# A change to a kernel

A Trainium2 kernel in raw Bass. Each change is traced through the code before it is run; then its result is given, and at the end why.

## The inputs

From the reference program:

~~~python
kernel_name = 'mk_seq_preln_d1_jaxref_r4_f49497'
_drawn_inputs = setup_inputs
def setup_inputs(seed: int=0):
    np.random.seed(seed)
    _w = jnp.asarray
    def _L0_attn_setup():
        import jax, jax.numpy as jnp
        import numpy as np
        D_MODEL = 512
        GN_EPS = 1e-05
        key = jax.random.key(seed)
        ks = jax.random.split(key, 6)
        B, T, D = (4, 512, D_MODEL)
        s = 1.0 / np.sqrt(D)
        return {'x': jax.random.normal(ks[0], (B, T, D), dtype=jnp.float32), 'Wr': jax.random.normal(ks[1], (D, D), dtype=jnp.float32) * s, 'Wk': jax.random.normal(ks[2], (D, D), dtype=jnp.float32) * s, 'Wv': jax.random.normal(ks[3], (D, D), dtype=jnp.float32) * s, 'Wo': jax.random.normal(ks[4], (D, D), dtype=jnp.float32) * s, 'decay': jnp.ones((D,), dtype=jnp.float32) * 0.99, 'gn_weight': jnp.ones((D,), dtype=jnp.float32), 'gn_bias': jnp.zeros((D,), dtype=jnp.float32)}
    _L0_attn_in = _L0_attn_setup()
    def _L0_ffn_setup():
        import jax, jax.numpy as jnp
        import numpy as np
        E = 64
        K = 4
        H = 512
        I = 384
        C = 64
        B, S = (1, 512)
        key = jax.random.key(seed)
        ks = jax.random.split(key, 8)
        sh = 1.0 / np.sqrt(H).astype(np.float32)
        si = 1.0 / np.sqrt(I).astype(np.float32)
        return {'x': jax.random.normal(ks[0], (B, S, H), jnp.float32), 'w_router': jax.random.normal(ks[1], (E, H), jnp.float32) * sh, 'w_gate': jax.random.normal(ks[2], (E, H, I), jnp.float32) * sh, 'w_up': jax.random.normal(ks[3], (E, H, I), jnp.float32) * sh, 'w_down': jax.random.normal(ks[4], (E, I, H), jnp.float32) * si, 'w_sh_gate': jax.random.normal(ks[5], (H, I), jnp.float32) * sh, 'w_sh_up': jax.random.normal(ks[6], (H, I), jnp.float32) * sh, 'w_sh_down': jax.random.normal(ks[7], (I, H), jnp.float32) * si}
    _L0_ffn_in = _L0_ffn_setup()
    _d = {'L0_attn_x': _L0_attn_in['x'], 'L0_attn_Wr': _L0_attn_in['Wr'], 'L0_attn_Wk': _L0_attn_in['Wk'], 'L0_attn_Wv': _L0_attn_in['Wv'], 'L0_attn_Wo': _L0_attn_in['Wo'], 'L0_attn_decay': _L0_attn_in['decay'], 'L0_attn_gn_weight': _L0_attn_in['gn_weight'], 'L0_attn_gn_bias': _L0_attn_in['gn_bias'], 'L0_ffn_w_router': _L0_ffn_in['w_router'], 'L0_ffn_w_gate': _L0_ffn_in['w_gate'], 'L0_ffn_w_up': _L0_ffn_in['w_up'], 'L0_ffn_w_down': _L0_ffn_in['w_down'], 'L0_ffn_w_sh_gate': _L0_ffn_in['w_sh_gate'], 'L0_ffn_w_sh_up': _L0_ffn_in['w_sh_up'], 'L0_ffn_w_sh_down': _L0_ffn_in['w_sh_down']}
    _x0 = _d['L0_attn_x']
    _d['L0_attn_x'] = jax.random.normal(jax.random.fold_in(jax.random.key(seed), 1), (2, 1024, 512), dtype=_x0.dtype)
    del _x0
    return _d
def setup_inputs(seed=0):
    import zlib
    import numpy as np
    out = dict(_drawn_inputs(seed))
    spreads = {'L0_attn_decay': (0.9900000095367432, 0.2),
     'L0_attn_gn_weight': (1.0, 0.2),
     'L0_attn_gn_bias': (0.0, 0.1)}
    factors = {}
    for name, (base, spread) in spreads.items():
        noise = np.random.default_rng([zlib.crc32(name.encode()), seed]).standard_normal(out[name].shape)
        drawn = base * np.exp(spread * noise) if base else spread * noise
        out[name] = jnp.asarray(drawn.astype(out[name].dtype))
    for name, factor in factors.items():
        out[name] = (out[name] * factor).astype(out[name].dtype)
    return out
~~~

## The kernel

This version passes the check below. Parts that the changes do not touch are left out, as marked.

~~~python
from contextlib import ExitStack
import concourse.bass as bass
from concourse import mybir
F32 = mybir.dt.float32
F32R = mybir.dt.float32r
U32 = mybir.dt.uint32
I32 = mybir.dt.int32
BF16 = mybir.dt.bfloat16
ALU = mybir.AluOpType
ACT = mybir.ActivationFunctionType
AX = mybir.AxisListType
P = 128
SEQS, T, D = 2, 1024, 512
TOKENS = SEQS * T
KC = D // P
TILES = T // P
HALF = 512
STEPS = KC * T // HALF
E, TOPK, I, C = 64, 4, 384, 64
IC = I // P
ROW = D + E
# ... lines 22 to 26 left out
W = KC * I
SLOTS = 3
PIECES = 2
FILL = 2 * PIECES * 16
# ... lines 31 to 36 stand in the diff
    xt_dram = nc.dram_tensor("xt_dram", [TOKENS // P, P, D], F32, kind="Internal").ap()
    with ExitStack() as ctx:
        def sem(name):
            return ctx.enter_context(nc.semaphore(name))
        def sem2(name):
            return [sem(f"{name}{u}") for u in range(2)]
        bank = [ctx.enter_context(nc.psum_tensor(f"bank{i}", [P, 512], F32)) for i in range(8)]
        ps_r, ps_k, ps_v, ps_t = bank[0:2], bank[2:4], bank[4:6], bank[6:8]
        ps_y, ps_l, ps_mean = [ps_r[0], ps_v[0], ps_r[1], ps_v[1]], ps_k, ps_k[1]
        ps_g, ps_u, ps_xt, ps_ht, ps_d = bank[0:2], bank[2:4], bank[4], bank[5], bank[6:8]
        ps_tok = ps_ht[:, I:I + P]
        start = (nc.sbuf_base + 63) // 64 * 64
        top = [start]
        def room(size):
            at = top[0]
            top[0] += size
            return at
        def tile(name, shape, dt=F32, at=None):
            size = 4
            for n in shape[1:]:
                size *= n
            return nc.alloc_sbuf_tensor_at(name, shape, dt, offset=room((size + 31) // 32 * 32) if at is None else at)
# ... lines 59 to 68 left out
        wo_at = room(2 * KC * D * 4)
# ... lines 70 to 76 left out
        RING = 4
        ring = [tile(f"ring{i}", [P, D], at=ring_at + i * 2048) for i in range(RING)]
        assert ring_at + RING * 2048 <= top[0]
        xhi_at = room(4 * K4)
        x_hi = tile("x_hi", [P, KC, T], F32R, at=xhi_at)
        scale_at, inv_at, out_at = room(4 * K4), room(4 * K4), room(8 * K4)
        scale, inv = tile("scale", [P, KC, T], at=scale_at), tile("inv", [P, KC, T], at=inv_at)
        out_hi, out_lo = (tile(f"out_{n}", [P, KC, T], F32R, at=out_at + i * 4 * K4) for i, n in enumerate(("hi", "lo")))
        raw = [tile(f"{n}_raw", [P, KC, D], at=out_at + i * 2 * K4) for i, n in enumerate(("wr", "wv", "wk", "wo"))]
        rx_at, vx_at, st_at = room(K4), room(K4), room(K4)
        r_sb = [tile(f"r_sb{u}", [P, HALF], at=rx_at + u * 2048) for u in range(2)]
        v_sb = [tile(f"v_sb{u}", [P, HALF], at=vx_at + u * 2048) for u in range(2)]
        state = [tile(f"state{u}", [P, HALF], at=st_at + u * 2048) for u in range(2)]
        carry = tile("carry", [P, KC])
        row = tile("row", [P, D], at=st_at)
        pos_i = tile("pos_i", [P, T], I32, at=st_at)
        xin_at, xn_at, xw_at = room(K4), room(K4), room(K4)
        xin = [tile(f"xin{u}", [P, D], at=xin_at + u * 2048) for u in range(2)]
        xn = [tile(f"xn{u}", [P, D], at=xn_at + u * 2048) for u in range(2)]
        kv = tile("kv", [P, HALF], at=xw_at)
        x2_second = tile("x2_second", [P, TILES, D], at=inv_at)
        x2 = [ring[n % RING] for n in range(TILES)] + [x2_second[:, n, :] for n in range(TILES)]
        xw_spots = [xw_at, xw_at + 2048, vx_at, vx_at + 2048]
# ... lines 100 to 106 stand in the diff
        rstd = [tile(f"rstd{u}", [P, 1]) for u in range(4)]
        neg_mean = [tile(f"neg_mean{u}", [P, 1]) for u in range(4)]
        shift = [tile(f"shift{u}", [P, 1]) for u in range(4)]
# ... lines 110 to 116 left out
        mask = tile("mask", [P, TILES, E], BF16, at=xn_at)
        wgt = tile("wgt", [P, TILES, E], at=xn_at + 2048)
# ... lines 119 to 121 left out
        cand = tile("cand", [E, 2 * C], at=xin_at + 1024)
        slots = tile("slots", [E, C], at=xin_at + 512)
        bump = tile("bump", [E, C], at=xin_at + 768)
        tok2 = tile("tok2", [E, 2, C], at=xin_at)
# ... lines 126 to 132 left out
        arena_end = top[0]
        top[0] = xhi_at
        sh_sb = tile("sh_sb", [P, 3, W])
# ... lines 136 to 151 stand in the diff
        xg = [[tile(f"xg{r}{u}", [P, ROW], at=wo_at + (2 * r + u) * ROW * 4) for u in range(2)] for r in range(3)]
        assert 6 * ROW * 4 <= 2 * KC * D * 4
        ctx.enter_context(nc.sbuf_tensor("arena", [P, (arena_end - nc.sbuf_base + 3) // 4], F32))
# ... lines 155 to 158 left out
        def down(r, u, e):
            return slot(r, u)[:, e, 2, :].rearrange("p (c n) -> p c n", c=IC)
        sh_gu = [sh_sb[:, w, :].rearrange("p (c n) -> p c n", c=KC) for w in range(2)]
        sh_dn = sh_sb[:, 2, :].rearrange("p (c n) -> p c n", c=IC)
        def fill_matrix(eng, j, r, u, k):
            for e in range(2):
                src = (w_gate, w_up, w_down)[k][bass.ds(j * 4 + (u * 2 + e), 1)].rearrange("a (p c) n -> (a p) (c n)", p=P)
                for h in range(PIECES):
                    cols = slice(h * W // PIECES, (h + 1) * W // PIECES)
                    eng.dma_start(slot(r, u)[:, e, k, cols], src[:, cols]).then_inc(w_full[(2 * r + u) % SLOTS][k], 16)
# ... lines 169 to 177 stand in the diff
        dec_in, vectors_in = sem("dec_in"), sem("vectors_in")
        raw_in = [sem(f"raw_in{i}") for i in range(4)]
        router_in = sem("router_in")
# ... lines 181 to 200 left out
        dve_seq = sem("dve_seq")
# ... lines 202 to 208 left out
        y_ready = sem("y_ready")
        x2_done, xw_ready = sem("x2_done"), sem("xw_ready")
        xw_turned, xwT_ready = sem("xw_turned"), sem("xwT_ready")
        logit_ready, logit_copied = sem("logit_ready"), sem("logit_copied")
        x2_stored, xw_stored, xwT_stored = ([sem(f"{n}{i}") for i in range(4)] for n in ("x2_stored", "xw_stored", "xwT_stored"))
# ... lines 214 to 219 stand in the diff
        tok_ready, tok_turned, idx_ready = sem("tok_ready"), sem("tok_turned"), sem("idx_ready")
        w_full = [[sem(f"w_full{s}_{k}") for k in range(3)] for s in range(SLOTS)]
# ... lines 222 to 224 left out
        g_ready, u_ready, sg_ready, gu_ready, gu_turned, guT_ready, d_ready = (
            [sem(f"{n}{u}") for u in range(3)]
            for n in ("g_ready", "u_ready", "sg_ready", "gu_ready", "gu_turned", "guT_ready", "d_ready"))
        y_out, ym_ready, yS_ready = sem2("y_out"), sem2("ym_ready"), sem("yS_ready")
# ... lines 229 to 231 left out
        added = sem("added")
# ... lines 233 to 243 left out
        class Steps:
            def __init__(self, eng, s):
                self.eng, self.s, self.base, self.n = eng, s, 0, 0
            def then(self, ins, apart=False):
                self.n += 1
                ins.then_inc(self.s, 1)
# ... lines 250 to 256 left out
        def _(sp):
            def load_x(n, place):
                dst, full, _ = place(n)
                sp.dma_start(dst[:, :], x[n * P:(n + 1) * P, :]).then_inc(full, 16)
            def wait(s, v):
                need(sp, s, v)
                if not isinstance(v, int):
                    sp.nop(nofuse=True)
            def load_matrix(j, r, u, k):
# ... lines 266 to 272 stand in the diff
                load_x(n, xin_place)
            sp.dma_start(dec[:, 0, :], decay.rearrange("(p c) -> p c", c=KC)).then_inc(dec_in, 16)
            for n in range(2, 4):
                load_x(n, xin_place)
            for i, w in enumerate((wr, wv, wk)):
                sp.dma_start(raw[i][:, :, :], w.rearrange("(p c) n -> p c n", c=KC)).then_inc(raw_in[i], 16)
            sp.dma_start(gnw_sb[:, :], gn_w.rearrange("(p c) -> p c", c=KC)).then_inc(vectors_in, 16)
            sp.dma_start(gnb_sb[:, :], gn_b.rearrange("(p c) -> p c", c=KC)).then_inc(vectors_in, 16)
            sp.dma_start(raw[3][:, :, :], wo.rearrange("(p c) n -> p c n", c=KC)).then_inc(raw_in[3], 16)
            for n in range(4, 6):
                load_x(n, xin_place)
            sp.dma_start(router_sb[:, :, :], w_router.rearrange("(p c) n -> p c n", c=KC)).then_inc(router_in, 16)
            for n in range(6, TILES + 2):
                sp.wait_ge(xn_ready, n - 6 + 1 if n < TILES else n - TILES + 5)
                load_x(n, xin_place)
            sp.wait_ge(xn_ready, TILES)
            for n in range(RING):
                load_x(n, xc_place)
            for n in range(RING, TILES):
                sp.wait_ge(xn_ready, TILES + n - RING + 1)
                load_x(TILES + n - 2, xin_place)
                sp.wait_ge(x2_stored[n % RING], 16)
                sp.wait_ge(xw_ready, n - RING + 1)
                load_x(n, xc_place)
            for n in range(2 * TILES - 2, 2 * TILES):
                sp.wait_ge(xn_ready, n - 1)
                load_x(n, xin_place)
            sp.wait_ge(vscaled, 2 * STEPS)
            for n in range(TILES, 2 * TILES, 2):
                sp.dma_start(x2_second[:, n - TILES:n - TILES + 2, :],
                             x[n * P:(n + 2) * P, :].rearrange("(a p) m -> p a m", p=P)).then_inc(xc_place(n)[1], 16)
            sp.wait_ge(k_ready, 2 * STEPS)
            sp.wait_ge(out_done, 2 * STEPS)
            for k in range(3):
                load_matrix(0, 0, 0, k)
            for k, w in enumerate((sh_gate, sh_up, sh_down)):
                sp.dma_start(sh_sb[:, k, :], w.rearrange("(p c) n -> p (c n)", p=P)).then_inc(sh_full, 16)
# ... lines 310 to 337 stand in the diff
            for j in range(SHARED - 1, GROUPS):
                group(j, j % 3, last=j == GROUPS - 1, shared=j + 1 < SHARED)
        @block.gpsimd
        def _(pool):
# ... lines 342 to 360 left out
            for i in (0, 2):
                for c in range(KC):
                    if c == 0:
                        pool.wait_ge(hi_ready, i + 1)
                    ins = pool.tensor_tensor(w_lo[i][:, c, :], raw[i][:, c, :], w_hi[i][:, c, :].bitcast(F32), ALU.subtract)
                ins.then_inc(lo_ready, 1)
# ... lines 367 to 383 left out
            def add_row(n):
# ... lines 385 to 388 left out
                pool.tensor_tensor(x2[n][:, :], x2[n][:, :], row[:, :], ALU.add).then_inc(xrow_done, 1)
# ... lines 390 to 449 left out
            def gather(j, r, u):
                need(pool, xg_turned[u], j - 2)
                need(pool, wcol_ready[u], j - 2)
                seq.then(pool.tensor_copy(gidx[r][u][:, :], pair_idx[:, bass.ds(j * 2 + u, 1)]), apart=True)
                pool.indirect_dma_start(out=xg[r][u][:, :], out_offset=None, in_=xw_dram[:, :],
                                        in_offset=bass.IndirectOffsetOnAxis(ap=gidx[r][u][:, :], axis=0),
                                        ).then_inc(xg_full[r][u], 16)
            def add_group(j, thirds, r):
# ... lines 458 to 490 stand in the diff
            add_group(1, 0, 1)
            before = seq.n
            with pool.Fori(0, (GROUPS - 4) // 3) as i:
                seq.loop(i, 6, before)
                for n in range(3):
                    for u in range(2):
                        gather(i * 3 + (n + 4), (n + 4) % 3, u)
# ... lines 498 to 501 left out
            pool.wait_ge(added, landed(GROUPS - 1, (GROUPS - 1) // 3, (GROUPS - 1) % 3, 1))
        @block.scalar
        def _(act):
# ... lines 505 to 512 left out
            def step(s):
# ... lines 514 to 517 left out
                if s == STEPS:
                    act.wait_ge(logit_ready, TILES)
                    for i in range(4):
                        act.wait_ge(xwT_stored[i], 16 * TILES // 4)
# ... lines 522 to 524 left out
                if s == STEPS:
                    act.wait_ge(xw_turned, TILES)
                    for i in range(4):
                        act.wait_ge(xw_stored[i], 16 * TILES // 4)
                act.activation(v_sb[u][:, :], ps_v[u][:, :], ACT.Copy).then_inc(vcopy_done, 1)
            def out_high(s):
# ... lines 531 to 535 left out
                if s == STEPS:
                    act.wait_ge(y_ready, TILES)
# ... lines 538 to 543 left out
                               bias=shift[u][:, :]).then_inc(xn_ready, 1)
            def turned_xw(n):
                b = n // TILES
# ... lines 547 to 564 stand in the diff
            def exponentials(b):
                act.wait_ge(diff_ready, 2 * (b + 1))
                act.activation(wgt[:, :, :], wgt[:, :, :], ACT.Exp).then_inc(exp_done, 1)
# ... lines 568 to 603 left out
                for n in turned_after(s):
                    turned_x(n)
            out_high(STEPS - 1)
# ... lines 607 to 613 stand in the diff
                    turned_x(TILES + 1 + i)
                if i + 2 < TILES:
                    norm_x(TILES + 2 + i, 3 + 2 * i)
            for s in range(STEPS, 2 * STEPS):
                step(s)
                if s > STEPS:
                    out_high(s - 1)
# ... lines 621 to 636 stand in the diff
                act.activation(xT[u][:, :, :], ps_xt[:, :].rearrange("p (c t) -> p c t", c=KC),
                               ACT.Copy).then_inc(xT_ready[u], 1)
            def silu(j, n, u):
                act.wait_ge(g_ready[n], j + 1)
                need(act, gu_ready[n], j)
                act.activation(sg[n][:, :], ps_g[u][:, 0:I], ACT.Silu).then_inc(sg_ready[n], 1)
            def shared_out(t, place):
                act.wait_ge(d_ready[2], t + 1)
                act.activation(yS[:, place, :], ps_d[1][:, :], ACT.Copy).then_inc(yS_ready, 1)
            def group(j, thirds, r, left=LEAD):
                last, shared = left == 0, left >= LEAD
                def pair_out(u):
                    act.wait_ge(d_ready[u], j + 1)
                    need(act, m_ready[u], j)
                    act.activation(y[u][:, :], ps_d[0][:, :], ACT.Copy).then_inc(y_out[u], 1)
                    if left > u:
                        fill_matrix(act, j + 1 + u, (r + 1 + u) % 3, 1 - u, 2)
                if shared:
# ... lines 655 to 662 stand in the diff
                    turned_tokens(j + 1, 0)
                silu(j, 1, 0)
# ... lines 665 to 673 stand in the diff
                act.activation(guT[2][:, :, :], ps_xt[:, 0:I].rearrange("p (c t) -> p c t", c=IC),
                               ACT.Copy).then_inc(guT_ready[2], 1)
# ... lines 676 to 687 stand in the diff
                group(j, 0, j)
            with act.Fori(0, (SHARED - 4) // 3) as i:
                for n in range(3):
                    group(i * 3 + (n + 3), i + 1, n)
            for j in range(SHARED - 1, GROUPS):
                group(j, j // 3, j % 3, left=GROUPS - 1 - j)
        @block.vector
        def _(dve):
            seq = Steps(dve, dve_seq)
            norms = [0, 0]
            def give_variance(var):
                dve.tensor_scalar(var_eps[norms[0] % 4][:, :], var, LN_EPS, None, ALU.add).then_inc(var_ready, 1)
# ... lines 700 to 722 left out
            def x_low(n):
# ... lines 724 to 728 left out
                for k in range(KC):
                    t = slice(i * P, (i + 1) * P)
                    ins = dve.tensor_tensor(x_lo[k][:, t], ps_t[bank_n][:, k * P:(k + 1) * P],
                                            x_hi[:, k, t].bitcast(F32), ALU.subtract)
                ins.then_inc(xlo_ready, 1)
# ... lines 734 to 755 left out
            def partition_variance(b):
# ... lines 757 to 760 left out
                dve.scalar_tensor_tensor(out=gtmp[:, 2:3], in0=gtmp[:, 1:2], scalar=gtmp[:, 1:2], in1=gmv[:, 1:2],
                                         op0=ALU.mult, op1=ALU.add).then_inc(gpart_ready, 1)
# ... lines 763 to 772 left out
            def residual(n):
                dve.wait_ge(y_ready, n + 1)
                dve.wait_ge(xrow_done, n + 1)
                dve.scalar_tensor_tensor(out=x2[n][:, :], in0=ps_y[n % 4][:, :], scalar=grstd[:, :], in1=x2[n][:, :],
                                         op0=ALU.mult, op1=ALU.add).then_inc(x2_done, 1)
                dve.wait_ge(x2_done, n + 1)
                row_stats(x2[n])
            def second_norm(n):
                if 4 <= n < TILES:
                    dve.wait_ge(xw_turned, n - 3)
                    dve.wait_ge(xw_stored[n % 4], 16)
                normalise(x2[n], xw[n]).then_inc(xw_ready, 1)
# ... lines 785 to 787 left out
            def pick(b, h):
                tiles = slice(h * TILES // 2, (h + 1) * TILES // 2)
                dve.wait_ge(logit_copied, b * TILES + tiles.stop)
# ... lines 791 to 797 left out
                dve.tensor_tensor(wgt[:, tiles, :], logits[:, tiles, 0:E],
                                  top8[:, tiles, 0:1].to_broadcast([P, TILES // 2, E]), ALU.subtract).then_inc(diff_ready, 1)
# ... lines 800 to 804 left out
                dve.tensor_scalar(mask[:, tiles, :], logits[:, tiles, 0:E], TAKEN, None, ALU.is_equal).then_inc(mask_ready, 1)
                seq.then(dve.memset(logits[:, tiles, E:], SENTINEL))
            def make_keys(b):
                dve.wait_ge(mask_turned, 2 * (b + 1))
                dve.scalar_tensor_tensor(out=key[:, 0:HALF], in0=ps_t[0][:, :], scalar=MEMBER, in1=ramp[:, :],
                                         op0=ALU.mult, op1=ALU.add).then_inc(keys_made, 1)
                dve.wait_ge(keys_made, b + 1)
            def best_rounds(b, rounds):
                keys = key[:, 0:HALF + b * C]
                for k in rounds:
                    found = best[:, 8 * k:8 * k + 8]
                    if k < C // 8 - 1:
                        seq.then(dve.max(found, keys))
                        seq.then(dve.match_replace(keys, found, keys, -1.0))
                    else:
                        dve.max(found, keys).then_inc(best_ready, 1)
                        dve.wait_ge(best_ready, b + 1)
# ... lines 822 to 849 left out
            for c in range(KC):
                ins = dve.tensor_tensor(w_lo[1][:, c, :], raw[1][:, c, :], w_hi[1][:, c, :].bitcast(F32), ALU.subtract)
            ins.then_inc(v_lo_ready, 1)
# ... lines 853 to 925 left out
            def gated(j, n, u):
                dve.wait_ge(sg_ready[n], j + 1)
                dve.wait_ge(u_ready[n], j + 1)
                need(dve, gu_turned[n], j)
                dve.tensor_tensor(gu[n][:, :], sg[n][:, :], ps_u[u][:, 0:I], ALU.mult).then_inc(gu_ready[n], 1)
            def turn_copy(j, n, src):
                dve.wait_ge(gu_turned[n], j + 1)
                need(dve, d_ready[n], j)
                dve.tensor_copy(guT[n][:, :, :], src[:, 0:I].rearrange("p (c t) -> p c t", c=IC)).then_inc(guT_ready[n], 1)
# ... lines 935 to 944 left out
            pick(1, 1)
            make_keys(1)
# ... lines 947 to 955 stand in the diff
            seq.then(dve.tensor_tensor(slots[:, :], slots[:, :], bump[:, :], ALU.subtract))
            for h in range(2):
                dve.tensor_scalar(tok2[:, h, :], slots[:, :], -1.0, float(TOKENS), ALU.mult, ALU.add).then_inc(tok_ready, 1)
            dve.wait_ge(tok_turned, 1)
            dve.tensor_copy(pair_idx[0:C, :], chunk(ps_g[0][0:C, 0:E], 0, 2)).then_inc(idx_ready, 1)
            dve.tensor_copy(pair_idx[C:P, :], chunk(ps_g[0][C:P, 0:E], 1, 2)).then_inc(idx_ready, 1)
            dve.tensor_copy(pair_tok[0:C, :], chunk(ps_g[0][0:C, 0:E], 0, 2)).then_inc(pair_tok_ready, 1)
# ... lines 963 to 969 stand in the diff
                    dve.wait_ge(added, landed_before(j, thirds, r, u))
                dve.tensor_copy(ym[u][:, :], ps_d[0][:, :]).then_inc(ym_ready[u], 1)
            def same_tokens(j, r, u):
# ... lines 973 to 975 left out
                dve.scalar_tensor_tensor(out=midx[r][u][:, :], in0=twice[:, :], scalar=float(TOKENS), in1=tok_col[u][:, :],
                                         op0=ALU.mult, op1=ALU.add).then_inc(midx_ready[u], 1)
# ... lines 978 to 980 left out
            def group(j, thirds, r, shared=True, first=False):
                for u in range(2):
                    dve.tensor_copy(tok_col[u][:, :], pair_tok[:, bass.ds(j * 2 + u, 1)]).then_inc(tok_col_ready[u], 1)
                    dve.wait_ge(xg_full[r][u], thirds * 16 + 16)
                    dve.tensor_copy(wcol[r][u][0:C, :], xg[r][u][0:C, bass.ds(j * 4 + (D + 2 * u), 1)])
                    dve.tensor_copy(wcol[r][u][C:P, :], xg[r][u][C:P, bass.ds(j * 4 + (D + 2 * u + 1), 1)]).then_inc(wcol_ready[u], 1)
                dve.wait_ge(tok_col_ready[0], j + 1)
                same_tokens(j, r, 0)
                if shared:
                    gated(j + LEAD, 2, 1)
                if not first:
                    merged_out(j - 1, thirds - (r == 0), (r + 2) % 3, 1)
                gated(j, 0, 0)
                if shared:
                    turn_copy(j + LEAD, 2, ps_xt)
                turn_copy(j, 0, ps_ht)
                dve.wait_ge(tok_col_ready[1], j + 1)
                same_tokens(j, r, 1)
                merged_out(j, thirds, r, 0)
                gated(j, 1, 0)
                turn_copy(j, 1, ps_ht)
# ... lines 1002 to 1015 left out
        def _(pe):
            def turn_x(n):
# ... lines 1018 to 1020 left out
                for c in range(KC):
                    ins = pe.transpose(ps_t[bank_n][:, c * P:(c + 1) * P], chunk(xn[n % 2][:, :], c), ident[:, :])
                ins.then_inc(xn_turned, 1)
            def output_rows():
                pe.wait_ge(vectors_in, 16 * 2)
                pe.wait_ge(raw_in[3], 16)
                for ps, vector in ((ps_v[1], gnw_sb), (ps_k[1], gnb_sb)):
                    for c in range(KC):
                        ins = pe.matmul(ps[:, :], vector[:, c:c + 1].to_broadcast([P, P]), raw[3][:, c, :],
                                        start=(c == 0), stop=(c == KC - 1))
                    ins.then_inc(rows_ready, 1)
            def step(s):
# ... lines 1033 to 1039 left out
                for i, (ps, free, ready) in enumerate(((ps_r, sig_done, r_ready), (ps_v, vcopy_done, v_ready),
# ... lines 1041 to 1050 left out
                    for n, (w, xp) in enumerate(parts):
                        ins = pe.matmul(ps[u][:, :], w, xp, start=(n == 0), stop=(n == len(parts) - 1))
                    ins.then_inc(ready, 1)
# ... lines 1054 to 1057 left out
            def project(n):
# ... lines 1059 to 1069 left out
                for m, (o, w) in enumerate(parts):
                    ins = pe.matmul(ps_y[n % 4][:, :], o, w, start=(m == 0), stop=(m == len(parts) - 1))
                ins.then_inc(y_ready, 1)
            def turn_xw(n):
# ... lines 1074 to 1082 left out
                for c in range(KC):
                    ins = pe.transpose(ps_t[bank_n][:, c * P:(c + 1) * P], chunk(xw[n][:, :], c), ident[:, :])
                ins.then_inc(xw_turned, 1)
            def router(n):
# ... lines 1087 to 1091 left out
                for c in range(KC):
                    ins = pe.matmul(ps_l[n % 2][:, 0:E], xwT[n][:, c, :], router_sb[:, c, :],
                                    start=(c == 0), stop=(c == KC - 1))
                ins.then_inc(logit_ready, 1)
            def turn_masks(b, h):
# ... lines 1097 to 1100 left out
                for i in range(TILES // 2):
                    ins = pe.matmul(ps_t[0][h * E:(h + 1) * E, i * P:(i + 1) * P], mask[:, h * (TILES // 2) + i, :],
                                    ident_half[:, :], start=True, stop=True)
                ins.then_inc(mask_turned, 1)
            def move_best(b):
                pe.wait_ge(best_ready, b + 1)
                pe.matmul((ps_t[1], ps_u[0])[b][0:E, 0:C], ident[:, E:P], best[:, :], start=True, stop=True).then_inc(best_moved, 1)
# ... lines 1108 to 1138 left out
            for s in range(STEPS, 2 * STEPS):
# ... lines 1140 to 1143 left out
                if s == STEPS + 4:
                    move_best(0)
            first_projections(1)
            for i in range(TILES, 2 * TILES):
                if i + 4 < 2 * TILES:
                    project(i + 4)
                turn_xw(i)
# ... lines 1151 to 1160 stand in the diff
                ins.then_inc(ready, 1)
            def turn_shared(t):
                pe.wait_ge(gu_ready[2], t + 1)
                if isinstance(t, int) and t < LEAD:
                    need(pe, guT_ready[2], t)
                for c in range(IC):
                    ins = pe.transpose(ps_xt[:, c * P:(c + 1) * P], chunk(gu[2][:, :], c, IC), ident[:, :])
                ins.then_inc(gu_turned[2], 1)
            def down_shared(t):
                pe.wait_ge(guT_ready[2], t + 1)
                need(pe, yS_ready, t)
                for c in range(IC):
                    ins = pe.matmul(ps_d[1][:, :], guT[2][:, c, :], sh_dn[:, c, :],
                                    start=(c == 0), stop=(c == IC - 1))
                ins.then_inc(d_ready[2], 1)
            def turn_tokens(j, thirds, r, u, shared_done):
                pe.wait_ge(xg_full[r][u], thirds * 16 + 16)
                if u == 0:
                    pe.wait_ge(guT_ready[2], shared_done)
                    need(pe, xT_ready[1], j)
                else:
                    pe.wait_ge(xT_ready[0], j + 1)
                for c in range(KC):
                    ins = pe.transpose(ps_xt[:, c * P:(c + 1) * P], chunk(xg[r][u][:, 0:D], c), ident[:, :])
# ... lines 1185 to 1203 stand in the diff
            pe.wait_ge(idx_ready, 2)
            pe.wait_ge(pair_tok_ready, 3)
            def turn_tokens_of_pair(j, u):
                pe.wait_ge(tok_col_ready[u], j + 1)
                need(pe, same_ready[1 - u], j + u)
                pe.matmul(ps_tok[:, :], tok_col[u][:, :].to_broadcast([P, P]), ident[:, :],
                          start=True, stop=True).then_inc(tok_row_ready[u], 1)
            def merge_pair(j, u):
                pe.wait_ge(same_ready[u], j + 1)
                pe.wait_ge(y_out[u], j + 1)
                pe.matmul(ps_d[0][:, :], same[u][:, :], y[u][:, :], start=True, stop=True).then_inc(m_ready[u], 1)
            def group(j, thirds, r, last=False, shared=True, first=False):
                shared_done = j + (LEAD + 1) if shared else SHARED + LEAD
                def weights_in(u, k):
                    pe.wait_ge(w_full[(2 * r + u) % SLOTS][k], thirds * (2 * FILL) + FILL * ((2 * r + u) // SLOTS + 1))
                def gate_and_up(u):
                    pe.wait_ge(xT_ready[u], j + 1)
                    for w, (ps, ready) in enumerate(((ps_g[0], g_ready[u]), (ps_u[0], u_ready[u]))):
                        weights_in(u, w)
                        need(pe, (sg_ready, gu_ready)[w][1 - u], j + u)
                        for c in range(KC):
                            for e in range(2):
                                ins = pe.matmul(ps[e * C:(e + 1) * C, 0:I], xT[u][:, c, e * C:(e + 1) * C],
                                                gate_up(r, u, e, w)[:, c, :], start=(c == 0), stop=(c == KC - 1))
                        ins.then_inc(ready, 1)
                def turn_gated(n):
                    pe.wait_ge(gu_ready[n], j + 1)
                    if n == 0:
                        need(pe, guT_ready[1], j)
                    else:
                        pe.wait_ge(guT_ready[0], j + 1)
                    for c in range(IC):
                        ins = pe.transpose(ps_ht[:, c * P:(c + 1) * P], chunk(gu[n][:, :], c, IC), ident[:, :])
                    ins.then_inc(gu_turned[n], 1)
                def down_pair(u):
                    pe.wait_ge(guT_ready[u], j + 1)
                    weights_in(u, 2)
                    need(pe, ym_ready[1 - u], j + u)
                    for c in range(IC):
                        for e in range(2):
                            ins = pe.matmul(ps_d[0][e * C:(e + 1) * C, :], guT[u][:, c, e * C:(e + 1) * C],
                                            down(r, u, e)[:, c, :], start=(c == 0), stop=(c == IC - 1))
                    ins.then_inc(d_ready[u], 1)
# ... lines 1247 to 1253 stand in the diff
                if not shared:
                    merge_pair(j - 1, 1)
                if shared:
                    pe.wait_ge(xT_ready[1], j + 1)
                    turn_shared(j + LEAD)
                turn_gated(0)
                if shared:
                    down_shared(j + LEAD)
                down_pair(0)
                turn_tokens_of_pair(j, 1)
                if not last:
                    turn_tokens(j + 1, thirds + (r + 1) // 3, (r + 1) % 3, 0, shared_done)
                merge_pair(j, 0)
                gate_and_up(1)
                if not last:
                    turn_tokens(j + 1, thirds + (r + 1) // 3, (r + 1) % 3, 1, shared_done)
                turn_gated(1)
                down_pair(1)
            for u in range(2):
                turn_tokens(0, 0, 0, u, LEAD)
# ... lines 1274 to 1306 left out
~~~

## The check

Each version is built for the chip and then run in the instruction-level simulator with its race detector on. The run must end, and the outputs must be finite and agree with the reference within bounds. A version can fail by a data race, a semaphore race, a deadlock, NaN or inf, wrong values, a read of memory that it has not written, or a refusal by the build. The simulator fills memory that was never written with NaN and refuses most reads of bytes that still belong to an earlier tile.

## Change 1, to the kernel above

~~~diff
--- before.py
+++ after.py
@@ -31,6 +31,7 @@
 ADD = 16
 LEAD = 3
 SHARED = TOKENS // P - LEAD
+LATE = TOKENS // P - LEAD
 def moe_block(nc, x, wr, wk, wv, wo, decay, gn_w, gn_b, w_router, w_gate, w_up, w_down,
               sh_gate, sh_up, sh_down, out):
     xw_dram = nc.dram_tensor("xw_dram", [TOKENS, ROW], F32, kind="Internal").ap()
@@ -100,7 +101,8 @@
         xw_ring = [tile(f"xw_ring{i}", [P, D], at=a) for i, a in enumerate(xw_spots)]
         xw = [xw_ring[n % 4] for n in range(TILES)] + [tile(f"xw{n}", [P, D], at=(xin_at if n < 2 else scale_at) + n * 2048) for n in range(TILES)]
         xwT_ring = [tile(f"xwT{i}", [P, KC, P], at=a) for i, a in enumerate((rx_at, rx_at + 2048, vx_at, vx_at + 2048))]
-        xwT = [xwT_ring[n % 2] for n in range(TILES)] + [xwT_ring[n % 4] for n in range(TILES)]
+        xwT_late = [tile(f"xwT_late{i}", [P, KC, P], at=wo_at + (2 + i) * ROW * 4) for i in range(4)]
+        xwT = [xwT_ring[n % 2] for n in range(TILES)] + xwT_ring + xwT_late
         stats = tile("stats", [P, 6])
         mv = [tile(f"mv{u}", [P, 2]) for u in range(4)]
         var_eps = [tile(f"var_eps{u}", [P, 1]) for u in range(4)]
@@ -136,16 +138,16 @@
         xT = [tile(f"xT{u}", [P, KC, P]) for u in range(2)]
         xS = [tile(f"xS{r}", [P, KC, P], at=wo_at + 6 * ROW * 4 + r * 2048) for r in range(3)]
         assert 6 * ROW * 4 + 3 * 2048 <= 2 * KC * D * 4 + 2 * D * 4
-        sg = [tile(f"sg{n}", [P, I]) for n in range(3)]
-        gu = [tile(f"gu{n}", [P, I]) for n in range(3)]
-        guT = [tile(f"guT{n}", [P, IC, P]) for n in range(3)]
+        sg, gu = ([tile(f"{name}{n}", [P, I], at=None if n < 2 else xw_at + i * I * 4) for n in range(3)]
+                  for i, name in enumerate(("sg", "gu")))
+        guT = [tile(f"guT{n}", [P, IC, P], at=None if n < 2 else st_at + 2048) for n in range(3)]
         y = [tile(f"y{u}", [P, D]) for u in range(2)]
         ym = [tile(f"ym{u}", [P, D]) for u in range(2)]
         same = [tile(f"same{u}", [P, P]) for u in range(2)]
         shared_tok = tile("shared_tok", [P, C])
         yS = tile("yS", [P, 3, D], at=vx_at)
         assert st_at == vx_at + K4
-        assert top[0] <= out_at
+        assert top[0] <= inv_at + (LATE - TILES) * 2048
         w_at.append(out_at)
         assert out_at + 2 * 3 * W * 4 <= vx_at
         w_sb = [tile(f"w_sb{n}", [P, 2, 3, W], at=a) for n, a in enumerate(w_at)]
@@ -169,9 +171,11 @@
         def chunk(ap, c, n=KC):
             return ap.rearrange("p (m c) -> p c m", c=n)[:, c, :]
         def landed(j, thirds, r, u):
-            return (j * 2 + (thirds + (2 if u == 0 else 3 + (r == 2)))) * ADD
+            return (j * 2 + (thirds + (1 if u == 0 else 2 + (r == 2)))) * ADD
         def landed_before(j, thirds, r, u):
             return landed(j - 1, thirds - (r == 0), (r + 2) % 3, u)
+        def turned_stores(i):
+            return 16 * len(range(i, LATE, 4))
         def need(eng, s, v):
             if not isinstance(v, int) or v > 0:
                 eng.wait_ge(s, v)
@@ -214,6 +218,7 @@
         mask_ready, diff_ready, wgt_ready = sem("mask_ready"), sem("diff_ready"), sem("wgt_ready")
         exp_done = sem("exp_done")
         wgt_stored = sem("wgt_stored")
+        late_stored = sem("late_stored")
         masked, sums_ready = sem("masked"), sem("sums_ready")
         mask_turned, keys_made = sem("mask_turned"), sem("keys_made")
         best_ready, best_moved = sem("best_ready"), sem("best_moved")
@@ -266,7 +271,8 @@
                 wait((g_ready, u_ready, d_ready)[k][1 - u], j - 1 + u)
                 fill_matrix(sp, j, r, u, k)
             def load_shared_tile(t, r):
-                wait(u_ready[2], t - 2)
+                if not isinstance(t, int) or t >= 3:
+                    wait(u_ready[2], t + (LEAD - 2))
                 sp.dma_start(xS[r][:, :, :].rearrange("p c t -> p (c t)"),
                              xt_dram[bass.ds(t, 1)].rearrange("a p n -> (a p) n")).then_inc(xS_full[r], 16)
             for n in range(2):
@@ -310,28 +316,28 @@
             for k in range(3):
                 load_matrix(0, 0, 1, k)
             sp.wait_ge(y_ready, 2 * TILES)
+            for k in range(2):
+                load_matrix(1, 1, 0, k)
             sp.wait_ge(row_ready, SEQS)
             for t in range(3):
                 sp.wait_ge(xwT_stored[t], 16)
                 load_shared_tile(t, t)
             sp.wait_ge(logit_ready, 2 * TILES)
             for i in range(4):
-                sp.wait_ge(xwT_stored[i], 16 * SEQS * TILES // 4)
+                sp.wait_ge(xwT_stored[i], turned_stores(i))
+            load_matrix(1, 1, 0, 2)
             def load_even_pair(j, r, matrices=2, shared=True):
                 for k in range(matrices):
                     load_matrix(j, r, 0, k)
                     if k == 0 and shared:
-                        load_shared_tile(j + LEAD, (r + LEAD) % 3)
+                        load_shared_tile(j, r)
             def group(j, r, last=False, shared=True):
                 for k in range(2):
                     load_matrix(j, r, 1, k)
                 if not last:
                     load_even_pair(j + 1, (r + 1) % 3, shared=shared)
-            load_even_pair(1, 1, matrices=3, shared=False)
-            for t in range(3, 5):
-                load_shared_tile(t, t % 3)
             for j in range(1, 3):
-                group(j, j)
+                group(j, j, shared=j == 2)
             with sp.Fori(0, (SHARED - 4) // 3) as i:
                 for n in range(3):
                     group(i * 3 + (n + 3), n)
@@ -458,33 +464,37 @@
                 def add_pair(u, n):
                     pool.wait_ge(midx_ready[u], j + 1)
                     pool.wait_ge(ym_ready[u], j + 1)
-                    pool.wait_ge(added, n)
+                    need(pool, added, n)
                     pool.nop(nofuse=True)
                     pool.indirect_dma_start(out=out[:, :],
                                             out_offset=bass.IndirectOffsetOnAxis(ap=midx[r][u][:, :], axis=0),
                                             in_=ym[u][:, :], in_offset=None,
                                             bounds_check=TOKENS - 1, oob_is_err=False,
                                             compute_op=ALU.add).then_inc(added, ADD)
-                add_pair(0, ADD if isinstance(j, int) and j == 0 else landed_before(j, thirds, r, 1))
+                add_pair(0, 0 if isinstance(j, int) and j == 0 else landed_before(j, thirds, r, 1))
                 if r == 2:
                     tiles = 1 if isinstance(j, int) and j == GROUPS - 2 else 3
                     pool.wait_ge(yS_ready, TOKENS // P if tiles == 1 else j + (LEAD + 1))
                     pool.wait_ge(added, landed(j, thirds, r, 0))
                     pool.nop(nofuse=True)
-                    pool.dma_start(out[bass.ds((j + 1) * P, tiles * P), :].rearrange("(a p) m -> p a m", p=P),
+                    pool.dma_start(out[bass.ds((j - 2) * P, tiles * P), :].rearrange("(a p) m -> p a m", p=P),
                                    yS[:, 0:tiles, :], accum_op=ALU.add).then_inc(added, ADD)
                 add_pair(1, landed(j, thirds, r, 0) + ADD * (r == 2))
             for i in range(4):
-                pool.wait_ge(x2_stored[i], 16 * SEQS * TILES // 4)
                 pool.wait_ge(xw_stored[i], 16 * SEQS * TILES // 4)
             pool.wait_ge(wgt_stored, 16 * SEQS)
             pool.wait_ge(idx_ready, 2)
-            for j in range(3):
+            for u in range(2):
+                gather(0, 0, u)
+            pool.wait_ge(u_ready[2], LEAD)
+            for i in range(4):
+                pool.wait_ge(xwT_stored[i], turned_stores(i))
+            for j in range(1, 3):
                 for u in range(2):
                     gather(j, j, u)
-            pool.wait_ge(yS_ready, LEAD)
-            pool.dma_start(out[0:LEAD * P, :].rearrange("(a p) m -> p a m", p=P), yS[:, :, :],
-                           accum_op=ALU.add).then_inc(added, ADD)
+            for i in range(4):
+                pool.wait_ge(x2_stored[i], turned_stores(i))
+            pool.wait_ge(late_stored, 16 * LEAD)
             add_group(0, 0, 0)
             for u in range(2):
                 gather(3, 0, u)
@@ -547,18 +557,23 @@
                 act.wait_ge(xw_turned, n + 1)
                 if n % TILES == 0:
                     act.wait_ge(outlo_done, (b + 1) * STEPS)
-                last = n - (2 if n < TILES else 4)
-                if 0 <= last and not TILES <= n < TILES + 4:
+                last = n - 2
+                if 0 <= last < TILES - 2:
                     act.wait_ge(logit_ready, last + 1)
                     act.wait_ge(xwT_stored[last % 4], 16 * (last // 4 + 1))
+                if n == TILES + 4:
+                    act.wait_ge(y_ready, 2 * TILES)
                 act.activation(xwT[n][:, :, :], ps_t[n % 2 if b else 0][:, :].rearrange("p (c t) -> p c t", c=KC),
                                ACT.Copy).then_inc(xwT_ready, 1)
-            def store_rows(n):
-                rows = slice(n * P, (n + 1) * P)
+            def store_residual(n):
                 act.wait_ge(x2_done, n + 1)
-                act.dma_start(out[rows, :], x2[n][:, :]).then_inc(x2_stored[n % 4], 16)
+                act.dma_start(out[n * P:(n + 1) * P, :], x2[n][:, :]).then_inc(x2_stored[n % 4], 16)
+            def store_normed(n):
                 act.wait_ge(xw_ready, n + 1)
-                act.dma_start(xw_dram[rows, 0:D], xw[n][:, :]).then_inc(xw_stored[n % 4], 16)
+                act.dma_start(xw_dram[n * P:(n + 1) * P, 0:D], xw[n][:, :]).then_inc(xw_stored[n % 4], 16)
+            def store_late(t):
+                act.wait_ge(yS_ready, t + 1)
+                act.dma_start(out[(LATE + t) * P:(LATE + t + 1) * P, :], x2[LATE + t][:, :]).then_inc(late_stored, 16)
             def store_turned(n):
                 act.wait_ge(xwT_ready, n + 1)
                 act.dma_start(xt_dram[n], xwT[n][:, :, :].rearrange("p c t -> p (c t)")).then_inc(xwT_stored[n % 4], 16)
@@ -607,7 +622,8 @@
             turned_x(TILES)
             norm_x(TILES + 1, 1)
             for i in range(TILES):
-                store_rows(i)
+                store_residual(i)
+                store_normed(i)
                 turned_xw(i)
                 store_turned(i)
                 if i + 1 < TILES:
@@ -621,16 +637,19 @@
                 if s == STEPS + 1:
                     exponentials(0)
             out_high(2 * STEPS - 1)
-            for n in range(TILES, 2 * TILES):
+            for n in range(TILES, TILES + 4):
                 turned_xw(n)
-                if n < TILES + 4:
-                    store_rows(n)
-                    store_turned(n)
+                store_residual(n)
+                store_normed(n)
+                store_turned(n)
             for n in range(TILES + 4, 2 * TILES):
-                if n == 2 * TILES - 2:
-                    exponentials(1)
+                turned_xw(n)
+            for n in range(TILES + 4, 2 * TILES):
+                store_normed(n)
+            exponentials(1)
+            for n in range(TILES + 4, LATE):
+                store_residual(n)
                 store_turned(n)
-                store_rows(n)
             def turned_tokens(j, u):
                 act.wait_ge(xg_turned[u], j + 1)
                 need(act, u_ready[u], j)
@@ -655,8 +674,8 @@
                     silu(j + LEAD, 2, 1)
                 silu(j, 0, 0)
                 if shared:
-                    if r == 0:
-                        act.wait_ge(added, ADD if isinstance(j, int) and j == 0 else (j * 2 + thirds) * ADD)
+                    if r == 0 and not (isinstance(j, int) and j == 0):
+                        act.wait_ge(added, landed(j - 1, thirds - 1, 2, 0) + ADD)
                     shared_out(j + LEAD, r)
                 pair_out(0)
                 if not last:
@@ -665,9 +684,6 @@
                 if not last:
                     turned_tokens(j + 1, 1)
                 pair_out(1)
-            for i in range(4):
-                act.wait_ge(xw_stored[i], 16 * SEQS * TILES // 4)
-                act.wait_ge(xwT_stored[i], 16 * SEQS * TILES // 4)
             def shared_turn_copy(t):
                 act.wait_ge(gu_turned[2], t + 1)
                 need(act, d_ready[2], t)
@@ -676,12 +692,14 @@
             silu(0, 2, 1)
             silu(1, 2, 1)
             shared_turn_copy(0)
-            shared_out(0, 0)
             shared_turn_copy(1)
             silu(2, 2, 1)
-            shared_out(1, 1)
+            store_late(0)
             shared_turn_copy(2)
-            shared_out(2, 2)
+            store_late(1)
+            store_late(2)
+            for i in range(4):
+                act.wait_ge(x2_stored[i], turned_stores(i))
             for u in range(2):
                 turned_tokens(0, u)
             for j in range(3):
@@ -947,9 +965,8 @@
             best_rounds(1, range(2))
             weight_sums(1)
             gated(0, 2, 1)
-            best_rounds(1, range(2, 6))
+            best_rounds(1, range(2, 8))
             gated(1, 2, 1)
-            best_rounds(1, range(6, 8))
             dve.wait_ge(best_moved, 2)
             seq.then(dve.tensor_tensor(slots[:, :], best[0:E, :], ps_u[0][0:E, C - 1::-1], ALU.max))
             seq.then(dve.tensor_scalar(bump[:, :], slots[:, :], MEMBER, MEMBER, ALU.is_ge, ALU.mult))
@@ -963,7 +980,13 @@
             dve.tensor_copy(pair_tok[C:P, :], chunk(ps_g[0][C:P, 0:E], 1, 2)).then_inc(pair_tok_ready, 1)
             dve.memset(twice[:, :], 0.0).then_inc(pair_tok_ready, 1)
             dve.wait_ge(pair_tok_ready, 3)
+            def shared_residual(t):
+                dve.wait_ge(d_ready[2], t + 1)
+                dve.tensor_tensor(x2[LATE + t][:, :], ps_d[1][:, :], x2[LATE + t][:, :], ALU.add).then_inc(yS_ready, 1)
+            shared_residual(0)
             gated(2, 2, 1)
+            shared_residual(1)
+            shared_residual(2)
             def merged_out(j, thirds, r, u):
                 dve.wait_ge(m_ready[u], j + 1)
                 if not isinstance(j, int) or j:
@@ -1151,10 +1174,18 @@
                 if i > TILES:
                     router(i - 1)
             router(2 * TILES - 1)
-            def shared_product(t, thirds, r, w):
+            def late_product(t, w, chunks=range(KC)):
+                ps, ready = ((ps_g[1], g_ready[2]), (ps_u[1], u_ready[2]))[w]
+                need(pe, (sg_ready, gu_ready)[w][2], t)
+                for c in chunks:
+                    ins = pe.matmul(ps[:, 0:I], xwT[LATE + t][:, c, :], sh_gu[w][:, c, :],
+                                    start=(c == 0), stop=(c == KC - 1))
+                if c == KC - 1:
+                    ins.then_inc(ready, 1)
+            def shared_product(j, thirds, r, w):
                 pe.wait_ge(xS_full[r], thirds * 16 + 16)
                 ps, ready = ((ps_g[1], g_ready[2]), (ps_u[1], u_ready[2]))[w]
-                need(pe, (sg_ready, gu_ready)[w][2], t)
+                pe.wait_ge((sg_ready, gu_ready)[w][2], j + LEAD)
                 for c in range(KC):
                     ins = pe.matmul(ps[:, 0:I], xS[r][:, c, :], sh_gu[w][:, c, :],
                                     start=(c == 0), stop=(c == KC - 1))
@@ -1185,19 +1216,20 @@
                 ins.then_inc(xg_turned[u], 1)
             turn_masks(1, 0)
             pe.wait_ge(sh_full, 16 * 3)
-            shared_product(0, 0, 0, 0)
+            late_product(0, 0, range(2))
             turn_masks(1, 1)
-            shared_product(0, 0, 0, 1)
-            shared_product(1, 0, 1, 0)
+            late_product(0, 0, range(2, KC))
+            late_product(0, 1)
+            late_product(1, 0)
             turn_shared(0)
-            shared_product(1, 0, 1, 1)
+            late_product(1, 1)
             down_shared(0)
+            move_best(1)
             turn_shared(1)
-            shared_product(2, 0, 2, 0)
-            move_best(1)
             pe.wait_ge(tok_ready, 2)
             pe.transpose(ps_g[0][:, 0:E], tok2[:, :, :].rearrange("e a s -> e (a s)"), ident[0:E, 0:E]).then_inc(tok_turned, 1)
-            shared_product(2, 0, 2, 1)
+            late_product(2, 0)
+            late_product(2, 1)
             down_shared(1)
             turn_shared(2)
             down_shared(2)
@@ -1247,7 +1279,7 @@
                 turn_tokens_of_pair(j, 0)
                 if shared:
                     for w in range(2):
-                        shared_product(j + LEAD, thirds + (r + LEAD) // 3, (r + LEAD) % 3, w)
+                        shared_product(j, thirds, r, w)
                     if not first:
                         merge_pair(j - 1, 1)
                 gate_and_up(0)
~~~

### Trace

1. Hunks in order.
- `LATE = 13` is added.
- `xwT` gains `xwT_late` in the `wo_at` region.
- `sg[2]`, `gu[2]` move to `xw_at`, `guT[2]` to `st_at + 2048`; the space assert changes.
- `landed` loses one ADD; `turned_stores` is new; `late_stored` is new.
- SP: `load_shared_tile` thresholds, earlier `load_matrix(1, 1, 0, k)`, shifted tile indices.
- Pool: `add_pair` waits, `yS` rows, gather order, removal of the first `yS` add.
- ACT: `turned_xw` waits, split stores, `store_late`, `shared_out` wait, removal of the `xw_stored`/`xwT_stored` waits, new `x2_stored` waits.
- DVE: `best_rounds` order, `shared_residual`.
- PE: `late_product`, `shared_product` by j, earlier `move_best(1)`.

2. Space. From `xhi_at`: `sh_sb` 18432, `xT` 4096, two each of `sg`, `gu`, `guT` 9216, `y` 4096, `ym` 4096, `same` 1024, `shared_tok` 256, in all 41216. The bound is 32768 + 5 * 2048 = 43008, so the assert holds. `x2[13..15]` start at 43008 and stay untouched.

3. `xwT_late[i]` lies on xg slot 2+i, so `xwT[12..15]` cover `xg[1][0]` to `xg[2][1]`. Could the projections still read Wo there? `if n == TILES + 4: act.wait_ge(y_ready, 2 * TILES)` closes that. Could a gather overwrite them? `gather(0, 0, u)` uses slots 0 and 1; the others follow `pool.wait_ge(u_ready[2], LEAD)`, after the last late product, and the `xwT_stored` waits, which cover tile 12. Closed.

4. Store counts. Turned stores run for n = 0..12: semaphore 0 gets 0,4,8,12 = 64, the others 48. `turned_stores` gives 64, 48, 48, 48. Residual stores have the same range; the late three use `late_stored`, 48. The counts agree.

5. `load_matrix(1, 1, 0, k)` fills `w_sb[2]` at `out_at`. For e=1 the slices are k=0,1 at 18432..30720 and k=2 at 30720..36864. Only k=2 reaches `rx_at` (offset 32768), where `xwT[8]`, `xwT[9]` lie, and it follows the `xwT_stored` waits. For k=0,1 the `y_ready` wait covers the last readers of `out_hi`/`out_lo`. Closed.

6. Accumulations. `landed` for j=0 gives 16 and 32; j=2, u=0 gives 80, the `yS` add 96, u=1 112. ACT at j=3 waits `landed(2, 0, 2, 0) + ADD` = 96, which is after the `yS` read. At j=12 it waits 27 ADDs: 22 pair adds through group 10, three `yS` adds, the first add of group 11 and its `yS` add. The last wait, 37, equals 32 pairs plus five `yS` adds at j = 2,5,8,11,14. Rows at j=2 are 0..2; at j=14 one tile, row 12. Good.

7. Shared tiles. SP loads 0..2 first, tile 3 in `group(2, 2)`, tiles 4..12 in three loop trips. Reuse of `xS[r]` for tile t waits `u_ready[2]` at t+1, the count after the product of tile t-3 (three late plus t-2). Tile 12 brings `xS_full[0]` to 80, as j=12 with thirds=4 asks. Closed.

8. Deadlock. DVE does `gated(0)`, rounds 2..7, `gated(1)`; PE does `down_shared(0)`, `move_best(1)`, `turn_shared(1)`. `move_best` needs `best_ready` 2, signalled before `gated(1)`. PE `down_shared(1)` needs `yS_ready` 1 from `shared_residual(0)`, which needs `d_ready[2]` 1. `turn_shared(2)` needs `gated(2)`, whose products precede `down_shared(1)`. ACT meets `store_late(0)` after `silu(2, 2, 1)`. No cycle. `yS_ready` has DVE's three increments before ACT's, since `down_shared(3)` waits for 3.

9. The removed ACT waits. `xw_stored` and `xwT_stored` in full stood before the first shared `silu`. Which buffers relied on them? `xT`, `sg[0]`, `gu[0]` lie on `xw[10..]`: `turned_tokens` follows `xg_full`, and the gather waits on every `xw_stored`. Closed. `y`, `ym`, `same` lie on `x2[8..11]`: ACT now waits `x2_stored`, and PE's `turn_tokens(0, 0, 0, 1)` waits `xT_ready[0]`, so DVE's `same` write is ordered too.

10. `yS` starts at `vx_at`. Place 0 is vx_at..vx_at+2048, exactly `xwT_ring[2]`, which holds `xwT[10]`. `store_turned(10)` reads it by DMA and signals `xwT_stored[2]`, 48. The first writer is now `shared_out(3, 0)` in ACT's `group(0, 0, 0)`, whose `added` wait is skipped for j=0. Does anything order them? It waits `d_ready[2]` 4. PE reaches that through `shared_product(0, 0, 0, w)`, which needs `xS_full[0]` 16; SP issues that load after only `xwT_stored[t], 16` for t=0..2. Gate and up use `w_full[0]`, filled earlier. `turn_tokens(0)` needs `gather(0, 0, u)`, issued before Pool's `xwT_stored` waits. DVE's `turn_copy(3, 2, ps_xt)` adds no store wait. The full waits on SP and Pool lead to `w_full[2][2]`, `xg[1]` and what is loaded or gathered after them, all first used after `down_shared(3)`.

11. Could ACT's `x2_stored` wait stand in, since `store_residual(12)` is issued on the same queue after `store_turned(10)`? The Trainium skill's DMA page states that completion is not FIFO per issuing engine and that the ordering is the full completion semaphore. So it does not; the old code had ACT itself wait for `xwT_stored[2]`. Place 1 (`xwT[11]`) is written in group 1, behind `gather(1)`, and is ordered.

12. A second place: `slots`, `bump`, `tok2` lie on `xw[8]` at `xin_at`. The old order passed from ACT's `xw_stored` waits through `shared_turn_copy(0)`, `down_shared(0)`, `move_best(1)` to DVE's `slots` write. That chain is gone; a DVE wait may stand in the left-out lines, so this one stays open.

13. New operands. `shared_residual` reads PSUM `ps_d[1]` and SBUF `x2`, one PSUM input, legal on VectorE. `late_product` splits its group on bank 1 around `turn_masks(1, 1)`, which writes bank 6, so no flag is disturbed.

14. Weighing: counts, space and liveness hold. The exposed place is the `yS` place 0 write against the DMA read of `xwT[10]`, with no printed semaphore path, and a possible second one at `xin_at`. The store is issued long before, so the bytes would probably be right; an ordering check should still object. The forecast is a data race, with some doubt because of left-out lines.

Verdict before the run: it fails with a data race (chance of passing: 36 in 100).

### Result

The version failed with a data race.

~~~text
RaceCondition: Single-core race (core 0)
WRITE(slots_156) without proper synchronization with prior op READ(xw0_105) that updates xw_stored0 to 48, but this WRITE only waited on xw_stored0 >= 32. The prior op is SDMA packets on HWDGE queue of Activation (qActDynamicHW) engines 0,1,2,3,4,5,6,7,8,9,10,11,12,13,14,15 (#25 on engine 0).
Prior Instruction I-1610 : ACT DMACopy wait:S[xw_ready]>=9 out=[dt.float32@xw_dram_set+589824:[[576, 128], [1, 512]]] in=[dt.float32@xw0_105_set:[[512, 128], [1, 512]]] queue=qActDynamicHW mode=Copy oob_is_err=True cce_op=AluOpType.bypass single_packet=False ant_dge_precooked=True  update:S[xw_stored0]+=16
Current Instruction I-3008 : DVE TensorTensor wait:S[best_moved]>=2 out=[dt.float32@slots_156_set:[[64, 64], [1, 64]]] in=[dt.float32@best_154_set:[[64, 64], [1, 64]], dt.float32@bank2_set+63:[[512, 64], [-1, 64]]] op=AluOpType.max  update:S[dve_seq]++1
~~~

## Trying a fix

Step 12 left this place open: DVE's `slots` write (I-3008) overlays `xw[8]`, whose store (I-1610) brings `xw_stored0` to 48, while DVE had seen only 32. DVE needs the full `xw_stored` counts, and `xwT_stored` too for step 10's `yS` place.

~~~diff
--- before.py
+++ after.py
@@ -969,4 +969,7 @@
             gated(1, 2, 1)
             dve.wait_ge(best_moved, 2)
+            for i in range(4):
+                dve.wait_ge(xw_stored[i], 16 * SEQS * TILES // 4)
+                dve.wait_ge(xwT_stored[i], turned_stores(i))
             seq.then(dve.tensor_tensor(slots[:, :], best[0:E, :], ps_u[0][0:E, C - 1::-1], ALU.max))
             seq.then(dve.tensor_scalar(bump[:, :], slots[:, :], MEMBER, MEMBER, ALU.is_ge, ALU.mult))
~~~

The waits for 64 cover the store of tile 8 before `slots`, `bump` and `tok2`. `shared_out(3, 0)` follows DVE's `turn_copy(3, 2, ps_xt)` through `down_shared(3)`, so `yS` place 0 is ordered as well. Full counts leave no increment uncounted. ACT issues these stores without needing `slots`, so no cycle appears, and space is unchanged. The risk is another overlay that the first race hid, or one in left-out lines. Chance of passing: 71 in 100.

The patched version passed the check.

The run confirms that the detected race is gone and that no other fault shows; the patched version was not run on a chip. The patch cures the fault but adds more order than needed. "DVE needs the full `xw_stored` counts, and `xwT_stored` too" is false: only `xw_stored[0]` is needed, since ACT's `x2_stored[0]` wait already covers step 10's pair. That follows from the printed code.

## Why change 1 failed

The deciding rule, from the Trainium skill's DMA page, is that the full completion semaphore shows a DMA done. Before the change, ACT's full `xw_stored` waits stood ahead of DVE's write and gave it that order. A chip could be harmed: a late read would store `slots` values into `xw_dram`. The store is issued long before, so actual harm is likely rare; not run.

The trace in hindsight. The outcome was reached mainly by a wrong cause. Step 12 named the real pair and the lost chain, then left it open on left-out lines; the result settles that no such wait stands there.

Step 11 is false: "So it does not". `store_turned(10)` precedes `store_residual(12)` on ACT's queue, and each spans 128 partitions, so k = 16. The Trainium skill says an increment lands after every earlier write of its engine; ACT's `x2_stored[0]` wait, 64, thus covers the pair.

Step 14 is false: "no printed semaphore path". Step 9 is false: "`y`, `ym`, `same` lie on `x2[8..11]`"; `y[0]` starts 1024 bytes earlier, in `xw[15]`. The same step is also false that all of `xT` lies on `xw[10..]`: `xT[0]` ends where `xw[10]` begins.

To carry over. When a change deletes waits on DMA stores, list every tile laid over the stored buffers and follow each first writer's semaphore chain, other engines included. Before calling two DMAs of one queue unordered, compare their engine counts.
